# A change to a kernel

A Trainium2 kernel in raw Bass. Each change is traced through the code before it is run; then its result is given, and at the end why.

## The inputs

From the reference program:

~~~python
kernel_name = 'mk_decoder_preln_d2_seqx_r4_87e854'
~~~

The reference program's inputs, by name, type and shape:

~~~text
x: float32 [16, 256, 256]
ctx_1024: float32 [16, 256, 256]
fside_BxSxS2_0: float32 [16, 256, 256]
mask_BxS2_if1: int32 [16, 256]
L0_attn_q: float32 [256]
L0_attn_k: float32 [256]
L0_attn_log_decay: float32 [16]
L0_attn_norm_weight: float32 [256]
L0_attn_o_w: float32 [256, 256]
L0_xattn_Wq: float32 [256, 256]
L0_xattn_bq: float32 [256]
L0_xattn_Wk: float32 [256, 256]
L0_xattn_bk: float32 [256]
L0_xattn_Wv: float32 [256, 256]
L0_xattn_bv: float32 [256]
L0_xattn_Wo: float32 [256, 256]
L0_xattn_bo: float32 [256]
L0_ffn_gate_w: float32 [8, 256]
L0_ffn_w1: float32 [8, 256, 1024]
L0_ffn_b1: float32 [8, 1024]
L0_ffn_w2: float32 [8, 1024, 256]
L0_ffn_b2: float32 [8, 256]
L1_attn_ln1_g: float32 [256]
L1_attn_ln1_b: float32 [256]
L1_attn_ln2_g: float32 [256]
L1_attn_ln2_b: float32 [256]
L1_attn_time_decay: float32 [256]
L1_attn_time_first: float32 [256]
L1_attn_time_mix_k: float32 [256]
L1_attn_time_mix_v: float32 [256]
L1_attn_time_mix_r: float32 [256]
L1_attn_att_Wk: float32 [256, 256]
L1_attn_att_Wv: float32 [256, 256]
L1_attn_att_Wr: float32 [256, 256]
L1_attn_att_Wo: float32 [256, 256]
L1_attn_cm_k: float32 [256]
L1_attn_cm_r: float32 [256]
L1_attn_ffn_Wk: float32 [1024, 256]
L1_attn_ffn_Wr: float32 [256, 256]
L1_attn_ffn_Wv: float32 [256, 1024]
L1_xattn_Wq: float32 [256, 256]
L1_xattn_bq: float32 [256]
L1_xattn_Wk: float32 [256, 256]
L1_xattn_bk: float32 [256]
L1_xattn_Wv: float32 [256, 256]
L1_xattn_bv: float32 [256]
L1_xattn_Wo: float32 [256, 256]
L1_xattn_bo: float32 [256]
L1_xattn_lambda_bias: float32 []
L1_ffn_weight: float32 [256, 256]
L1_ffn_bias: float32 [256]
~~~

## The kernel

This version passes the check below. Parts that the changes do not touch are left out, as marked.

~~~python
from contextlib import ExitStack
import concourse.bass as bass
from concourse import mybir
F32 = mybir.dt.float32
BF16 = mybir.dt.bfloat16
F16 = mybir.dt.float16
FP8 = mybir.dt.float8e4
I32 = mybir.dt.int32
U32 = mybir.dt.uint32
ALU = mybir.AluOpType
ACT = mybir.ActivationFunctionType
AX = mybir.AxisListType
P = 128
B = 16
S = 256
# ... lines 16 to 25 left out
HEAD = 1
class Chain:
    def __init__(self, eng, sem):
        self.eng, self.sem, self.n = eng, sem, 0
    def done(self, ins):
        self.n += 1
        return ins.then_inc(self.sem, 1)
    def wait(self):
        self.eng.wait_ge(self.sem, self.n)
    def close(self):
        self.wait()
        self.eng.sem_clear(self.sem)
        self.n = 0
def wait_alone(eng, stood, *waits):
    for sem, n in waits:
        eng.wait_ge(sem, n + HEAD)
    eng.sem_inc(stood, 1)
# ... lines 43 to 59 left out
def layer_norm_stats(dve, chain, src, stats, aggr, measured):
    for t in range(TB):
        chain.done(dve.bn_stats(stats[:, t, :], src(t)))
    chain.wait()
    for t in range(TB):
        last = dve.bn_aggr(aggr[:, t, :], stats[:, t, :])
# ... lines 66 to 72 left out
        last = dve.tensor_scalar(out(t), src(t), aggr[:, t, 0:1], rstd[:, t:t + 1], ALU.subtract, ALU.mult)
# ... lines 74 to 79 left out
    after = 1 if ahead == 1 else 3
# ... lines 81 to 93 left out
class Phase:
# ... lines 95 to 114 left out
    def block(self):
        self.nc.all_engine_barrier()
        for sem in self.sems:
            if sem not in self.no_head:
                self.nc.sync.sem_inc(sem, HEAD)
# ... lines 120 to 125 left out
def decay_attention(nc, ins, X, x):
    with Phase(nc, "dec") as ph:
# ... lines 128 to 278 left out
        def _(dve):
# ... lines 280 to 284 left out
            chain.wait()
# ... lines 286 to 331 left out
def cross_attention(nc, ins, X, layer, causal):
# ... lines 333 to 335 left out
    with Phase(nc, f"xa{layer}") as ph:
# ... lines 337 to 383 left out
        names = ("loaded_w loaded_c ident_ready turned freed consts cast ones_set "
                 "measured var_eps rstd_ready normed turned_c turned_x x_ready c_ready k_proj k_read q_proj q_read v_proj v_read "
                 "q_ready k_ready v_ready off_ready neg_ready scored shifted exped p_turned p_copied_a p_copied_v pv sums_read sums_turned "
                 "o_ready turned_o oT_ready y_ready y_read y_biased added chain_v chain_a chain_p stood_v stood_p").split()
        (loaded_w, loaded_c, ident_ready, turned, freed, consts, cast, ones_set,
         measured, var_eps, rstd_ready, normed, turned_c, turned_x, x_ready, c_ready, k_proj, k_read, q_proj, q_read, v_proj, v_read,
         q_ready, k_ready, v_ready, off_ready, neg_ready, scored, shifted, exped, p_turned, p_copied_a, p_copied_v, pv, sums_read, sums_turned,
         o_ready, turned_o, oT_ready, y_ready, y_read, y_biased, added, chain_v, chain_a, chain_p, stood_v, stood_p) = (
# ... lines 392 to 438 left out
        def _(pool):
# ... lines 440 to 447 left out
            chain.wait()
# ... lines 449 to 451 left out
            chain.wait()
# ... lines 453 to 455 left out
            chain.wait()
            pool.sem_inc(ones_set, 1)
            def prepare(b, h, s):
# ... lines 459 to 467 left out
                pool.sem_inc(stood_p, 1)
# ... lines 469 to 479 left out
            def finish_values(b, s):
# ... lines 481 to 485 left out
                chain.wait()
# ... lines 487 to 748 left out
        def _(dve):
# ... lines 750 to 772 left out
            def finish_queries(b, s):
# ... lines 774 to 778 left out
                chain.wait()
# ... lines 780 to 793 left out
            if low:
                chain.done(dve.tensor_copy(rows_d[:, :, :], rows[:, :, :]))
                chain.done(dve.tensor_copy(q_r[:, 0, 0:2 * DC], flat(cols[:, :, :])))
                chain.wait()
                chain.done(dve.tensor_copy(flat(cols_d[:, :, :]), q_r[:, 0, 0:2 * DC]))
            else:
                chain.wait()
# ... lines 801 to 804 left out
            chain.wait()
            dve.sem_inc(consts, 1)
# ... lines 807 to 815 left out
            def normalise(t, done):
# ... lines 817 to 819 left out
                chain.wait()
# ... lines 821 to 826 left out
            for b, h, s in turns(dve, drain=True):
                for n in range(UNITS):
                    if at(b, B) and n > LAST:
                        break
                    if not at(b, B):
                        t = n // PAIRS
                        if n == 0:
                            dve.wait_ge(neg_ready, b + 1 + HEAD)
                            dve.sem_inc(stood_v, 1)
                        if live(b, n - RB):
                            wait_alone(dve, stood_v, (scored, UNITS * b + n + 1), (exped, UNITS * b + n - RB + 1))
# ... lines 838 to 887 left out
def experts_ffn(nc, ins, X, place_i, wt, rows_out):
    tokens = nc.dram_tensor("moe_tokens", (B * S, D), F32, kind="Internal").ap()
    with Phase(nc, "moe") as ph:
# ... lines 891 to 923 left out
        before = ph.sb("before", [P, NT, E])
# ... lines 925 to 957 left out
        s_ = {n: ph.own(n) if n.startswith(OWN) else ph.sem(n) for n in names}
# ... lines 959 to 997 left out
        def _(pool):
# ... lines 999 to 1006 left out
            chain.wait()
# ... lines 1008 to 1012 left out
            chain.wait()
# ... lines 1014 to 1016 left out
            chain.wait()
            pool.sem_inc(s_["set_up"], 1)
# ... lines 1019 to 1155 left out
        def _(dve):
            chain = Chain(dve, s_["chain_v"])
            def step(ins_):
                chain.done(ins_)
                chain.wait()
# ... lines 1161 to 1199 left out
            chain.wait()
            dve.sem_inc(s_["gap_ready"], 1)
# ... lines 1202 to 1214 left out
            chain.wait()
# ... lines 1216 to 1261 left out
                dve.wait_ge(s_["gT_turned"], j + 1 + HEAD)
                dve.tensor_copy(gT[:, r % 2, :, 0:tiles(j) * P], p_t[:, 0:width].rearrange("p (c n) -> p c n", c=DC)).then_inc(s_["gT_ready"], 1)
            read_rows(0, 0)
            for j, r, i in groups(dve):
                e = expert_of(dve, j)
                if not isinstance(j, int) or j < NG - 1:
                    read_rows(j + 1, (r + 1) % RING)
                dve.wait_ge(s_["y_ready"], j + 1 + HEAD)
                if earlier(j, 2):
                    dve.wait_ge(kept[r % 2], 16 * (RING // 2 * i + r // 2) + HEAD)
                for t in range(tiles(j)):
                    last = dve.tensor_tensor(gy[:, r % 2, t, :], p_y[:, t * D:(t + 1) * D], b2[:, bass.ds(e, 1), :].rearrange("p a d -> p (a d)"), ALU.add)
                last.then_inc(s_["gy_ready"], 1)
            dve.wait_ge(s_["gy_ready"], NG + HEAD)
def ended(b):
    return isinstance(b, int) and b == B
def time_channel_mix(nc, ins, X, place_i, wt, rows_out):
    L = "L1_attn_"
    with Phase(nc, "mix") as ph:
        ident = ph.sb("ident", [P, P])
        minus_half = ph.sb("minus_half", [P, 2, TB])
        w_nat = ph.sb("w_nat", [P, 5, DC, D])
        fk_nat = ph.sb("fk_nat", [P, HC, D])
        fv_nat = ph.sb("fv_nat", [P, DC, HID])
        w = ph.sb("w", [P, 5, DC, D])
        fk = ph.sb("fk", [P, DC, HID])
        fv = ph.sb("fv", [P, HC, D])
        vec_names = ("ln1_g", "ln1_b", "ln2_g", "ln2_b", "time_mix_k", "time_mix_v", "time_mix_r",
                     "cm_k", "cm_r", "time_decay", "time_first")
        vec = ph.sb("vec", [P, len(vec_names), DC])
        at = {n: i for i, n in enumerate(vec_names)}
        def col(n, c):
            return vec[:, at[n], c:c + 1]
        fade = ph.sb("fade", [P, DC])
        decay = ph.sb("decay", [P, DC])
        minus_first = ph.sb("minus_first", [P, DC])
        stats = ph.sb("stats", [P, 2, TB, 6])
        aggr = ph.sb("aggr", [P, 2, TB, 2])
        scale_x = ph.sb("scale_x", [P, 2, TB])
        shift_x = ph.sb("shift_x", [P, 2, TB])
        mean_x = ph.sb("mean_x", [P, TB])
        scale_z = ph.sb("scale_z", [P, TB])
        shift_z = ph.sb("shift_z", [P, TB])
        mean_z = ph.sb("mean_z", [P, TB])
        Y = ph.sb("Y", [P, NT, D])
        which = ph.sb("which", [P, 2, 2, TB], U32)
        got = ph.sb("got", [P, 2, 2, TB, D])
        yn = ph.sb("yn", [P, TB, D])
        zn = ph.sb("zn", [P, TB, D])
        xa = ph.sb("xa", [P, DC, S + 1])
        xc = ph.sb("xc", [P, DC, S + 1])
        dif = ph.sb("dif", [P, DC, S])
        dif2 = ph.sb("dif2", [P, DC, S])
        mixed = ph.sb("mixed", [P, 3, DC, S])
        mixed2 = ph.sb("mixed2", [P, 2, DC, S])
        run = ph.sb("run", [P, DC, S + 1])
        num = ph.sb("num", [P, DC, S + 1])
        den = ph.sb("den", [P, DC, S + 1])
        lead = ph.sb("lead", [P, DC, S])
        vals = ph.sb("vals", [P, DC, S])
        keep = ph.sb("keep", [P, 2, DC, S])
        read = ph.sb("read", [P, 2, DC, S])
        fall, gain = keep[:, 0, :, :], keep[:, 1, :, :]
        e_old, e_new = read[:, 0, :, :], read[:, 1, :, :]
        gain_v = ph.sb("gain_v", [P, DC, S])
        th = ph.sb("th", [P, DC, S])
        a = ph.sb("a", [P, DC, S])
        a2 = ph.sb("a2", [P, DC, S])
        a3 = ph.sb("a3", [P, DC, S])
        inv = ph.sb("inv", [P, DC, S])
        gated = ph.sb("gated", [P, DC, S])
        mixed_out = ph.sb("mixed_out", [P, DC, S])
        hid = ph.sb("hid", [P, HC, S])
        hid_sq = ph.sb("hid_sq", [P, HC, S])
        th2 = ph.sb("th2", [P, TB, D])
        g = ph.sb("g", [P, TB, D])
        p_t = ph.ps("p_t")
        p_k, p_v, p_r = ph.ps("p_k"), ph.ps("p_v"), ph.ps("p_r")
        p_h = [ph.ps(f"p_h{i}") for i in range(2)]
        p_kv, p_y = ph.ps("p_kv"), ph.ps("p_y")
# ... lines 1342 to 1348 stand in the diff
        fetched = [ph.own(f"loaded_got{s}") for s in range(2)]
        block = ph.block()
        n_blocks = (5 * 4 + 16 + 16) // 4
        def since(b, n):
            return not isinstance(b, int) or b >= n
        @block.sync
        def _(sp):
            for n, m in enumerate(("att_Wk", "att_Wv", "att_Wr", "att_Wo", "ffn_Wr")):
                sp.dma_start(w_nat[:, n, :, :], ins[L + m].rearrange("(c p) d -> p c d", p=P)).then_inc(s_["loaded"], 16)
            sp.dma_start(fk_nat[:, :, :], ins[L + "ffn_Wk"].rearrange("(c p) d -> p c d", p=P)).then_inc(s_["loaded"], 16)
            sp.dma_start(fv_nat[:, :, :], ins[L + "ffn_Wv"].rearrange("(c p) d -> p c d", p=P)).then_inc(s_["loaded"], 16)
            with nc.allow_non_contiguous_dma(reason="vectors of 256 numbers"):
                for n, m in enumerate(vec_names):
                    sp.dma_start(vec[:, n, :], columns(ins[L + m])).then_inc(s_["loaded"], 16)
        n_loads = 7 + len(vec_names)
        @block.gpsimd
        def _(pool):
            make_identity(pool, ident[:, :], s_["ident_ready"])
            chain = Chain(pool, s_["chain_p"])
            chain.done(pool.memset(minus_half[:, :, :], -0.5))
            chain.done(pool.memset(xa[:, :, 0:1], 0.0))
            chain.done(pool.memset(xc[:, :, 0:1], 0.0))
            chain.done(pool.memset(run[:, :, 0:1], -1e38))
            chain.done(pool.memset(num[:, :, 0:1], 0.0))
            chain.done(pool.memset(den[:, :, 0:1], 0.0))
            chain.wait()
            pool.sem_inc(s_["set_up"], 1)
            chain.close()
            def roots_x(n):
                wait_alone(pool, s_["stood_p"], (s_["measured_x"], n + 1))
                pool.tensor_tensor(scale_x[:, :, :], scale_x[:, :, :], minus_half[:, :, :], ALU.pow).then_inc(s_["root_x"], 1)
                wait_alone(pool, s_["stood_p"], (s_["root_x"], n + 1))
                pool.tensor_tensor(shift_x[:, :, :], scale_x[:, :, :], mean_x[:, :].unsqueeze(1).broadcast_to([P, 2, TB]),
                                   ALU.mult).then_inc(s_["scaled_x"], 1)
            def roots_z(b):
                wait_alone(pool, s_["stood_p"], (s_["measured_z"], b + 1))
                pool.tensor_tensor(scale_z[:, :], scale_z[:, :], minus_half[:, 0, :], ALU.pow).then_inc(s_["root_z"], 1)
                wait_alone(pool, s_["stood_p"], (s_["root_z"], b + 1))
                pool.tensor_tensor(shift_z[:, :], scale_z[:, :], mean_z[:, :], ALU.mult).then_inc(s_["scaled_z"], 1)
            def weigh(n):
                pool.wait_ge(s_["keep_ready"], n + 1 + HEAD)
                pool.wait_ge(s_["vals_ready"], n + 1 + HEAD)
                if since(n, 1):
                    pool.wait_ge(s_["scans_ready"], n + HEAD)
                pool.tensor_tensor(gain_v[:, :, :], gain, vals[:, :, :], ALU.mult).then_inc(s_["gain_v_ready"], 1)
            def change(n):
                pool.wait_ge(s_["xa_ready"], n + 1 + HEAD)
                if since(n, 1):
                    pool.wait_ge(s_["mixed_ready"], 3 * n + HEAD)
# ... lines 1398 to 1409 stand in the diff
                pool.tensor_tensor(a2[:, :, :], e_old, num[:, :, 0:S], ALU.mult).then_inc(s_["part_b"], 1)
                pool.wait_ge(s_["part_b"], n + 1 + HEAD)
                pool.tensor_tensor(a[:, :, :], a[:, :, :], a2[:, :, :], ALU.add).then_inc(s_["part_c"], 1)
            def add_y(b):
                pool.wait_ge(s_["x_ready"], TB * b + TB + HEAD)
                pool.tensor_tensor(X[:, bass.ds(TB * b, TB), :], X[:, bass.ds(TB * b, TB), :], Y[:, bass.ds(TB * b, TB), :], ALU.add).then_inc(s_["with_y"], 1)
            def add_g(b):
                wait_alone(pool, s_["stood_p"], (s_["g_ready"], b + 1), (s_["with_y"], b + 1))
                pool.tensor_tensor(X[:, bass.ds(TB * b, TB), :], X[:, bass.ds(TB * b, TB), :], g[:, :, :], ALU.add).then_inc(s_["added"], 1)
            def fetch(n, s):
                if since(n, 2):
                    wait_alone(pool, s_["stood_p"], (s_["combined"], n - 1))
                pool.tensor_copy(which[:, s, :, :], place_i[:, :, bass.ds(TB * n, TB)]).then_inc(s_["which_ready"], 1)
                wait_alone(pool, s_["stood_p"], (s_["which_ready"], n + 1))
                for k in range(2):
                    for t in range(TB):
                        pool.indirect_dma_start(got[:, s, k, t, :], None, rows_out,
                                                bass.IndirectOffsetOnAxis(ap=which[:, s, k, t:t + 1], axis=0)).then_inc(fetched[s], 16)
            fetch(0, 0)
            fetch(1, 1)
            roots_x(0)
            change(0)
            fetch(2, 0)
            weigh(0)
            roots_x(1)
            denominator(0)
            numerator(0)
            change(1)
            for b, h, s in turns(pool, drain=True, ahead=2):
                if not ended(b):
                    roots_z(b)
                if has_next(b):
                    weigh(b + 1)
                if has_next(b, 2):
                    roots_x(b + 2)
                if has_next(b):
                    denominator(b + 1)
                if has_next(b, 2):
                    change(b + 2)
                if has_next(b):
                    numerator(b + 1)
                if not first(b):
                    add_g(b - 1)
                if not ended(b):
                    add_y(b)
                if has_next(b, 3):
                    fetch(b + 3, 1 - s)
        @block.tensor
        def _(pe):
            pe.wait_ge(s_["loaded"], 16 * n_loads)
            pe.wait_ge(s_["ident_ready"], 2 + HEAD)
            blocks = [w_nat[:, n, ot, ct * P:(ct + 1) * P] for n in range(5) for ct in range(DC) for ot in range(DC)]
            blocks += [fk_nat[:, ot, ct * P:(ct + 1) * P] for ct in range(DC) for ot in range(HC)]
            blocks += [fv_nat[:, ot, ct * P:(ct + 1) * P] for ct in range(HC) for ot in range(DC)]
            transpose_blocks(pe, blocks, banks, ident[:, :], s_["turned"], s_["freed"])
            pe.wait_ge(s_["freed"], n_blocks + HEAD)
            pe.wait_ge(s_["consts"], 1 + HEAD)
            def turn(src, bank, done):
                for c in range(DC):
                    for t in range(TB):
                        last = pe.transpose(bank[:, c * S + t * P:c * S + (t + 1) * P], src[:, t, c * P:(c + 1) * P], ident[:, :])
                last.then_inc(done, 1)
            def project(n, m):
                bank = (p_k, p_v, p_r)[m]
                read_by = (s_["lead_ready"], s_["vals_ready"], s_["th_ready"])[m]
                pe.wait_ge(s_["mixed_ready"], 3 * n + m + 1 + HEAD)
                if since(n, 1):
                    pe.wait_ge(read_by, n + HEAD)
                for oc in range(DC):
                    for ic in range(DC):
                        last = pe.matmul(bank[:, oc * S:(oc + 1) * S], w[:, m, ic, oc * P:(oc + 1) * P], mixed[:, m, ic, :],
                                         start=(ic == 0), stop=(ic == DC - 1))
                last.then_inc(s_["projected"], 1)
            def attend(b):
                pe.wait_ge(s_["out_ready"], b + 1 + HEAD)
                if since(b, 1):
                    pe.wait_ge(s_["th2_ready"], b + HEAD)
                for t in range(TB):
                    for ic in range(DC):
                        last = pe.matmul(p_y[:, t * D:(t + 1) * D], mixed_out[:, ic, t * P:(t + 1) * P], w[:, 3, ic, :],
# ... lines 1490 to 1501 left out
            def turn_x(n, m):
                pe.wait_ge(s_["yn_ready"], n + 1 + HEAD)
                if m is not None:
                    pe.wait_ge(s_["xc_ready"], m + HEAD)
                turn(yn, p_t, s_["turned_x"])
            turn_x(0, None)
            for m in range(3):
                project(0, m)
            pe.wait_ge(s_["xa_ready"], 1 + HEAD)
            turn_x(1, None)
            for b, h, s in turns(pe, drain=True, ahead=2):
                if has_next(b):
                    project(b + 1, 0)
                if not ended(b):
                    attend(b)
                if has_next(b):
                    project(b + 1, 1)
                    project(b + 1, 2)
                if not first(b):
                    values_out(b - 1, 0)
                if not ended(b):
                    pe.wait_ge(s_["zn_ready"], b + 1 + HEAD)
                    pe.wait_ge(s_["xa_ready"], (b + 2 if has_next(b) else B) + HEAD)
                    turn(zn, p_t, s_["turned_m"])
                if not first(b):
                    values_out(b - 1, 1)
                if has_next(b, 2):
                    turn_x(b + 2, b + 1)
                if ended(b):
                    break
                pe.wait_ge(s_["mixed2_ready"], 2 * b + 1 + HEAD)
                for t in range(TB):
                    for ic in range(DC):
                        last = pe.matmul(p_y[:, t * D:(t + 1) * D], mixed2[:, 1, ic, t * P:(t + 1) * P], w[:, 4, ic, :],
                                         start=(ic == 0), stop=(ic == DC - 1))
                last.then_inc(s_["r2_ready"], 1)
                pe.wait_ge(s_["mixed2_ready"], 2 * b + 2 + HEAD)
                for m in range(HC // 2):
                    pe.wait_ge(s_["relu_ready"], HC // 2 * b + max(m - 1, 0) + HEAD)
                    for k in range(2):
                        for ic in range(DC):
                            last = pe.matmul(p_h[m % 2][:, k * S:(k + 1) * S], fk[:, ic, (2 * m + k) * P:(2 * m + k + 1) * P], mixed2[:, 0, ic, :],
                                             start=(ic == 0), stop=(ic == DC - 1))
                    last.then_inc(s_["hidden"], 1)
        @block.scalar
        def _(act):
            act.wait_ge(s_["loaded"], 16 * n_loads)
            act.wait_ge(s_["set_up"], 1 + HEAD)
            dests = [(flat(w[:, n, :, :]), 0.5 if n == 3 else 1.0) for n in range(5)]
            dests += [(fk[:, ct, g4 * 512:(g4 + 1) * 512], 1.0) for ct in range(DC) for g4 in range(2)]
            dests += [(flat(fv[:, 2 * g2:2 * g2 + 2, :]), 0.5) for g2 in range(HC // 2)]
            for n, (dest, by) in enumerate(dests):
                act.wait_ge(s_["turned"], n + 1 + HEAD)
                act.activation(dest, banks[n % len(banks)][:, :], ACT.Copy, scale=by).then_inc(s_["freed"], 1)
            act.activation(fade[:, :], vec[:, at["time_decay"], :], ACT.Exp).then_inc(s_["freed"], 1)
            act.wait_ge(s_["consts"], 1 + HEAD)
            def norm_x(n, k, out, done):
                for t in range(TB):
                    last = act.activation(out(t), tile_of(X, n, t), ACT.Identity, scale=scale_x[:, k, t:t + 1], bias=shift_x[:, k, t:t + 1])
                last.then_inc(done, 1)
            def norm_in(n):
                act.wait_ge(s_["scaled_x"], n + 1 + HEAD)
                if since(n, 1):
                    act.wait_ge(s_["turned_x"], n + HEAD)
                norm_x(n, 1, lambda t: yn[:, t, :], s_["yn_ready"])
            def norm_base(n):
                norm_x(n, 0, lambda t: tile_of(Y, n, t), s_["y_ready"])
            def read_input(n):
                act.wait_ge(s_["turned_x"], n + 1 + HEAD)
                if since(n, 1):
                    act.wait_ge(s_["mixed_ready"], 3 * n + HEAD)
                for c in range(DC):
                    last = act.activation(xa[:, c, 1:S + 1], p_t[:, c * S:(c + 1) * S], ACT.Identity, scale=col("ln1_g", c), bias=col("ln1_b", c))
                last.then_inc(s_["xa_ready"], 1)
            def read_values(n):
                act.wait_ge(s_["projected"], 3 * n + 2 + HEAD)
                if since(n, 1):
                    act.wait_ge(s_["part_c"], n + HEAD)
                act.activation(flat(vals[:, :, :]), p_v[:, :], ACT.Copy).then_inc(s_["vals_ready"], 1)
            def gate(n):
                act.wait_ge(s_["projected"], 3 * n + 3 + HEAD)
                if since(n, 1):
                    act.wait_ge(s_["out_ready"], n + HEAD)
                act.activation(flat(th[:, :, :]), p_r[:, :], ACT.Tanh, scale=0.5).then_inc(s_["th_ready"], 1)
            def powers(n, pair, before, above, below, part, done):
# ... lines 1587 to 1592 stand in the diff
                last.then_inc(part, 1)
                wait_alone(act, s_["stood_a"], (part, n + 1))
                act.activation(pair[:, :, :, :], pair[:, :, :, :], ACT.Exp, scale=-1.0).then_inc(done, 1)
            def keep_powers(n):
                powers(n, keep, s_["scans_ready"], lambda c: fade[:, c:c + 1], lambda c: decay[:, c:c + 1], s_["keep_lead"], s_["keep_ready"])
            def read_powers(n):
                powers(n, read, s_["part_c"], lambda c: col("time_first", c), lambda c: minus_first[:, c:c + 1], s_["read_lead"], s_["read_ready"])
            norm_in(0)
            norm_base(0)
            read_input(0)
            keep_powers(0)
            read_values(0)
            gate(0)
            read_powers(0)
            norm_in(1)
            norm_base(1)
            read_input(1)
            for b, h, s in turns(act, ahead=2):
                if has_next(b):
                    keep_powers(b + 1)
                    read_values(b + 1)
                act.wait_ge(s_["scaled_z"], b + 1 + HEAD)
                if since(b, 1):
                    act.wait_ge(s_["turned_m"], b + HEAD)
                for t in range(TB):
                    last = act.activation(zn[:, t, :], tile_of(Y, b, t), ACT.Identity, scale=scale_z[:, t:t + 1], bias=shift_z[:, t:t + 1])
                last.then_inc(s_["zn_ready"], 1)
                if has_next(b):
                    gate(b + 1)
                act.wait_ge(s_["turned_m"], b + 1 + HEAD)
                if since(b, 1):
                    act.wait_ge(s_["mixed2_ready"], 2 * b + HEAD)
                for c in range(DC):
                    last = act.activation(xc[:, c, 1:S + 1], p_t[:, c * S:(c + 1) * S], ACT.Identity, scale=col("ln2_g", c), bias=col("ln2_b", c))
                last.then_inc(s_["xc_ready"], 1)
                if has_next(b):
                    read_powers(b + 1)
                if has_next(b, 2):
                    norm_in(b + 2)
                    norm_base(b + 2)
                    read_input(b + 2)
                act.wait_ge(s_["r2_ready"], b + 1 + HEAD)
                if since(b, 1):
                    act.wait_ge(s_["g_ready"], b + HEAD)
                act.activation(flat(th2[:, :, :]), p_y[:, :], ACT.Tanh, scale=0.5).then_inc(s_["th2_ready"], 1)
                for m in range(HC // 2 + 1):
                    if m < HC // 2:
                        act.wait_ge(s_["hidden"], HC // 2 * b + m + 1 + HEAD)
                        act.activation(flat(hid[:, 2 * m:2 * m + 2, :]), p_h[m % 2][:, :], ACT.Relu).then_inc(s_["relu_ready"], 1)
                    if m == 0 and since(b, 1):
                        act.wait_ge(s_["kv_ready"], b + HEAD)
                    if m > 0:
                        act.wait_ge(s_["relu_ready"], HC // 2 * b + m + HEAD)
                        act.activation(hid_sq[:, 2 * m - 2:2 * m, :], hid[:, 2 * m - 2:2 * m, :], ACT.Square).then_inc(s_["squared"], 1)
        @block.vector
        def _(dve):
            chain = Chain(dve, s_["chain_v"])
            dve.wait_ge(s_["freed"], n_blocks + 1 + HEAD)
            chain.done(dve.tensor_scalar(decay[:, :], fade[:, :], -1.0, None, ALU.mult))
            chain.done(dve.tensor_scalar(minus_first[:, :], vec[:, at["time_first"], :], -1.0, None, ALU.mult))
            chain.wait()
            dve.sem_inc(s_["consts"], 1)
            chain.close()
            def mix(out, name, src, change, done):
                for c in range(DC):
                    last = dve.scalar_tensor_tensor(out[:, c, :], change[:, c, :], col(name, c), src[:, c, 0:S], ALU.mult, ALU.add)
                last.then_inc(done, 1)
            def combine(n, s, h):
                dve.wait_ge(fetched[s], 64 * h + 64)
                for k in range(2):
                    for t in range(TB):
                        last = dve.scalar_tensor_tensor(tile_of(X, n, t), got[:, s, k, t, :], wt[:, k, bass.ds(TB * n + t, 1)],
                                                        tile_of(X, n, t), ALU.mult, ALU.add)
                        chain.done(last)
                    chain.wait()
                dve.sem_inc(s_["combined"], 1)
            def centre(src, k):
                for t in range(TB):
                    chain.done(dve.bn_stats(stats[:, k, t, :], src(t)))
                chain.wait()
                for t in range(TB):
                    chain.done(dve.bn_aggr(aggr[:, k, t, :], stats[:, k, t, :]))
                chain.wait()
            def measure_x(n):
                centre(lambda t: tile_of(X, n, t), 0)
                if since(n, 1):
                    wait_alone(dve, s_["stood_v"], (s_["y_ready"], n))
                dve.tensor_scalar(scale_x[:, 0, :], aggr[:, 0, :, 1], LN_EPS, None, ALU.add)
                dve.tensor_scalar(scale_x[:, 1, :], aggr[:, 0, :, 1], 1.0 + LN_EPS, LN_EPS * LN_EPS, ALU.mult, ALU.add)
                dve.tensor_scalar(mean_x[:, :], aggr[:, 0, :, 0], -1.0, None, ALU.mult).then_inc(s_["measured_x"], 1)
            def mix_time(n):
                dve.wait_ge(s_["dif_ready"], n + 1 + HEAD)
                for m, nm in enumerate(("time_mix_k", "time_mix_v", "time_mix_r")):
                    if since(n, 1):
                        dve.wait_ge(s_["projected"], 3 * n - 2 + m + HEAD)
                    mix(mixed[:, m, :, :], nm, xa, dif, s_["mixed_ready"])
            kk = p_k[:, :].rearrange("p (c n) -> p c n", c=DC)
            def run_max(n):
                dve.wait_ge(s_["projected"], 3 * n + 1 + HEAD)
                for c in range(DC):
                    last = dve.tensor_tensor_scan(run[:, c, 1:S + 1], decay[:, c:c + 1].broadcast_to([P, S]), kk[:, c, :], -1e38, ALU.add, ALU.max)
                last.then_inc(s_["run_ready"], 1)
                dve.wait_ge(s_["run_ready"], n + 1 + HEAD)
                if since(n, 1):
                    dve.sem_inc(s_["stood_v"], 1)
                    wait_alone(dve, s_["stood_v"], (s_["keep_lead"], n), (s_["read_lead"], n))
                dve.tensor_tensor(lead[:, :, :], kk, run[:, :, 0:S], ALU.subtract).then_inc(s_["lead_ready"], 1)
            def run_sums(n):
# ... lines 1701 to 1710 stand in the diff
                    dve.wait_ge(s_["part_b"], n + HEAD)
                for c in range(DC):
# ... lines 1713 to 1719 stand in the diff
                dve.sem_inc(s_["stood_v"], 1)
                dve.wait_ge(s_["part_c"], n + 1 + HEAD)
                chain.done(dve.scalar_tensor_tensor(flat(gated[:, :, :]), flat(th[:, :, :]), 1.0, flat(a[:, :, :]), ALU.add, ALU.mult))
                chain.wait()
                if since(n, 1):
                    dve.wait_ge(s_["att_ready"], n + HEAD)
                dve.tensor_tensor(mixed_out[:, :, :], gated[:, :, :], inv[:, :, :], ALU.mult).then_inc(s_["out_ready"], 1)
            def close_batch(b):
                wait_alone(dve, s_["stood_v"], (s_["kv_ready"], b + 1), (s_["th2_ready"], b + 1))
                if since(b, 1):
                    dve.wait_ge(s_["added"], b + HEAD)
                dve.scalar_tensor_tensor(flat(g[:, :, :]), flat(th2[:, :, :]), 1.0, p_kv[:, :], ALU.add, ALU.mult).then_inc(s_["g_ready"], 1)
            combine(0, 0, 0)
            measure_x(0)
            mix_time(0)
            run_max(0)
            combine(1, 1, 0)
            measure_x(1)
            run_sums(0)
            invert(0)
            finish_time(0)
            mix_time(1)
            chain.close()
            for b, h, s in turns(dve, drain=True, ahead=2):
                if has_next(b):
                    run_max(b + 1)
                if not ended(b):
                    wait_alone(dve, s_["stood_v"], (s_["att_ready"], b + 1), (s_["y_ready"], b + 1))
                    for t in range(TB):
                        dve.tensor_tensor(tile_of(Y, b, t), p_y[:, t * D:(t + 1) * D], tile_of(Y, b, t), ALU.add).then_inc(s_["x_ready"], 1)
                    wait_alone(dve, s_["stood_v"], (s_["x_ready"], TB * b + TB))
                    centre(lambda t: tile_of(Y, b, t), 1)
                    if since(b, 1):
                        wait_alone(dve, s_["stood_v"], (s_["zn_ready"], b))
                    dve.tensor_scalar(scale_z[:, :], aggr[:, 1, :, 1], LN_EPS, None, ALU.add)
                    dve.tensor_scalar(mean_z[:, :], aggr[:, 1, :, 0], -1.0, None, ALU.mult).then_inc(s_["measured_z"], 1)
                if has_next(b, 2):
                    combine(b + 2, s, h + 1)
                    measure_x(b + 2)
                if has_next(b):
                    run_sums(b + 1)
                if not ended(b):
                    dve.wait_ge(s_["xc_ready"], b + 1 + HEAD)
                    chain.done(dve.tensor_tensor(dif2[:, :, :], xc[:, :, 1:S + 1], xc[:, :, 0:S], ALU.subtract))
                    chain.wait()
                    if since(b, 1):
                        wait_alone(dve, s_["stood_v"], (s_["r2_ready"], b), (s_["hidden"], HC // 2 * b))
                    for m, nm in ((1, "cm_r"), (0, "cm_k")):
                        mix(mixed2[:, m, :, :], nm, xc, dif2, s_["mixed2_ready"])
                if not first(b):
                    close_batch(b - 1)
                if has_next(b):
                    invert(b + 1)
                if has_next(b, 2):
                    mix_time(b + 2)
                if has_next(b):
                    finish_time(b + 1)
                chain.close()
            dve.wait_ge(s_["added"], B + HEAD)
def float8_ffn(nc, ins, X, out):
    FAR = 128.0
    with Phase(nc, "ffn") as ph:
        ident = ph.sb("ident", [P, P])
        ident_b = ph.sb("ident_b", [P, P], BF16)
        minus_half = ph.sb("minus_half", [P, TB])
        w_nat = ph.sb("w_nat", [P, DC, D])
        near8 = ph.sb("near8", [P, DC, D], FP8)
        far8 = ph.sb("far8", [P, DC, D], FP8)
        near = ph.sb("near", [P, DC, D])
        far = ph.sb("far", [P, DC, D])
        is_far = ph.sb("is_far", [P, DC, D])
        w_q = ph.sb("w_q", [P, DC, D], BF16)
        wt = ph.sb("wt", [P, DC, D], BF16)
        bias = ph.sb("bias", [P, D])
        stats = ph.sb("stats", [P, TB, 6])
        aggr = ph.sb("aggr", [P, TB, 2])
        rstd = ph.sb("rstd", [P, TB])
        xn = ph.sb("xn", [P, TB, D])
        x8 = ph.sb("x8", [P, TB, D], FP8)
        xq = ph.sb("xq", [P, 2, TB, D], BF16)
# ... lines 1800 to 1806 left out
        s_ = {n: ph.own(n) if n.startswith(OWN) else ph.sem(n) for n in names}
# ... lines 1808 to 1890 left out
        def _(dve):
            chain = Chain(dve, s_["chain_v"])
            def step(ins_):
                chain.done(ins_)
                chain.wait()
# ... lines 1896 to 1908 left out
            dve.sem_inc(s_["w_ready"], 1)
# ... lines 1910 to 1912 left out
            def norm(n):
# ... lines 1914 to 1916 left out
                chain.wait()
# ... lines 1918 to 1980 left out
~~~

## The check

Each version is built for the chip and then run in the instruction-level simulator with its race detector on. The run must end, and the outputs must be finite and agree with the reference within bounds. A version can fail by a data race, a semaphore race, a deadlock, NaN or inf, wrong values, a read of memory that it has not written, or a refusal by the build. The simulator fills memory that was never written with NaN and refuses most reads of bytes that still belong to an earlier tile.

## Change 1, to the kernel above

~~~diff
--- before.py
+++ after.py
@@ -1342,7 +1342,7 @@
         banks = [p_t, p_k, p_v, p_r, p_h[0], p_h[1], p_kv, p_y]
         names = ("loaded ident_ready set_up turned freed consts measured_x root_x scaled_x measured_z root_z scaled_z "
                  "yn_ready y_ready zn_ready turned_x xa_ready dif_ready mixed_ready projected run_ready lead_ready keep_lead read_lead "
-                 "keep_ready read_ready vals_ready th_ready gain_v_ready den_ready scans_ready den_part denom_ready part_a part_b part_c "
+                 "keep_ready read_ready vals_ready th_ready gain_v_ready scans_ready denom_ready part_a part_b part_c "
                  "out_ready att_ready x_ready turned_m xc_ready mixed2_ready r2_ready th2_ready hidden relu_ready squared kv_ready g_ready "
                  "with_y added which_ready combined chain_v chain_p stood_v stood_p stood_a").split()
         s_ = {n: ph.own(n) if n.startswith(OWN) else ph.sem(n) for n in names}
@@ -1398,12 +1398,8 @@
                 pool.tensor_tensor(dif[:, :, :], xa[:, :, 1:S + 1], xa[:, :, 0:S], ALU.subtract).then_inc(s_["dif_ready"], 1)
             def denominator(n):
                 pool.wait_ge(s_["read_ready"], n + 1 + HEAD)
-                pool.wait_ge(s_["den_ready"], n + 1 + HEAD)
                 if since(n, 1):
                     pool.wait_ge(s_["out_ready"], n + HEAD)
-                pool.tensor_tensor(a3[:, :, :], e_old, den[:, :, 0:S], ALU.mult).then_inc(s_["den_part"], 1)
-                pool.wait_ge(s_["den_part"], n + 1 + HEAD)
-                pool.tensor_tensor(a3[:, :, :], a3[:, :, :], e_new, ALU.add).then_inc(s_["denom_ready"], 1)
                 pool.tensor_tensor(a[:, :, :], e_new, vals[:, :, :], ALU.mult).then_inc(s_["part_a"], 1)
             def numerator(n):
                 pool.wait_ge(s_["scans_ready"], n + 1 + HEAD)
@@ -1587,6 +1583,8 @@
                 act.wait_ge(s_["lead_ready"], n + 1 + HEAD)
                 if since(n, 1):
                     act.wait_ge(before, n + HEAD)
+                    if pair is read:
+                        act.wait_ge(s_["denom_ready"], n + HEAD)
                 for c in range(DC):
                     act.activation(pair[:, 0, c, :], lead[:, c, :], ACT.Relu, bias=above(c))
                     last = act.activation(pair[:, 1, c, :], lead[:, c, :], ACT.Relu, scale=-1.0, bias=below(c))
@@ -1701,10 +1699,9 @@
                 dve.wait_ge(s_["keep_ready"], n + 1 + HEAD)
                 if since(n, 1):
                     dve.sem_inc(s_["stood_v"], 1)
-                    dve.wait_ge(s_["den_part"], n + HEAD)
                 for c in range(DC):
                     last = dve.tensor_tensor_scan(den[:, c, 1:S + 1], fall[:, c, :], gain[:, c, :], 0.0, ALU.mult, ALU.add)
-                last.then_inc(s_["den_ready"], 1)
+                chain.done(last)
                 dve.wait_ge(s_["gain_v_ready"], n + 1 + HEAD)
                 if since(n, 1):
                     dve.sem_inc(s_["stood_v"], 1)
@@ -1713,7 +1710,14 @@
                     last = dve.tensor_tensor_scan(num[:, c, 1:S + 1], fall[:, c, :], gain_v[:, c, :], 0.0, ALU.mult, ALU.add)
                 last.then_inc(s_["scans_ready"], 1)
             def invert(n):
-                dve.wait_ge(s_["denom_ready"], n + 1 + HEAD)
+                dve.wait_ge(s_["read_ready"], n + 1 + HEAD)
+                dve.sem_inc(s_["stood_v"], 1)
+                chain.wait()
+                chain.done(dve.tensor_tensor(a3[:, :, :], e_old, den[:, :, 0:S], ALU.mult))
+                chain.wait()
+                chain.done(dve.tensor_tensor(a3[:, :, :], a3[:, :, :], e_new, ALU.add))
+                chain.wait()
+                dve.sem_inc(s_["denom_ready"], 1)
                 chain.done(dve.reciprocal(inv[:, :, :], a3[:, :, :]))
             def finish_time(n):
                 dve.wait_ge(s_["th_ready"], n + 1 + HEAD)
~~~

### Trace

1. The diff, hunk by hunk.
 - Names: `den_ready` and `den_part` leave the list; `denom_ready` stays.
 - Pool `denominator`: two waits and both `a3` instructions go. The `read_ready` and `out_ready` waits and the `a` product remain.
 - Scalar `powers`: for `pair is read`, a wait on `denom_ready` at n + HEAD is added.
 - Vector `run_sums`: the `den_part` wait goes, and the last den scan now increments `chain_v`.
 - Vector `invert`: waits `read_ready`, computes `a3` in two steps, increments `denom_ready`, then takes the reciprocal. Buffers: `den`, `read`, `a3`, `inv`.

2. Names. Does any printed line still use a removed semaphore? The uses of `s_["den_ready"]` were Pool's wait and the scan's increment; those of `s_["den_part"]` were Pool's increment and wait and the `run_sums` wait. All are deleted. `denom_ready` now has one incrementer (Vector, in `invert`) and one waiter (Scalar). Lines 1490 to 1501 are left out and belong to the tensor engine's attend and values functions. `block()` gives `denom_ready` its HEAD of 1, unless it is in the unseen `no_head`; the old code waited on it with HEAD, so the count base fits.

3. Pool `denominator`. Is `vals` ready at `a = e_new * vals`? Pool runs `weigh(n)`, which waits `vals_ready` at n + 1 + HEAD, before `denominator(n)` both in the prologue and in the loop. Is `a` free? Its last reader is `gated` in `finish_time(n-1)`, and `out_ready` at n + HEAD comes after that. Both close. `numerator` still waits `part_b`, which follows `part_a` in Pool's program order on the same partitions, so the last addition reads a finished `a`; each Q7 core handles its own 16 partitions.

4. Does `den` column 0 exist for Vector? Pool writes it with `memset(den[:, :, 0:1], 0.0)` and raises `set_up` after `chain.wait()`. Vector has no printed wait on `set_up`. Scalar waits `set_up` at 1 + HEAD before its first copy, and its copies raise `freed`; Vector begins with `dve.wait_ge(s_["freed"], n_blocks + 1 + HEAD)`. That chain puts the memset before every Vector read of `den`.

5. The den scan to the product, on one engine. The Trainium skill warns that Vector's DRAIN does not make a same-engine read after write safe, so a semaphore is needed. `chain.done(last)` covers the last of the DC scans, and Vector is strict FIFO. `invert` does `chain.wait()` before reading `den`.
 Prologue: `combine(1)` and `measure_x(1)` leave a count k, already waited; `run_sums(0)` makes it k+1; `invert(0)` waits k+1. Product k+2, waited; sum k+3, waited; reciprocal k+4. `finish_time(0)` adds `gated` as k+5 and waits. Then `chain.close()` clears with nothing outstanding.

6. Middle trip, b = 5. `run_sums(6)` adds one to the chain. The `dif2` step adds one and waits for both. `invert(6)` waits again, adds two waited steps and the reciprocal; `finish_time(6)` waits. The trip ends in `chain.close()`, so a rolled iteration starts from zero each time. Last trips: at b = 15 `has_next` is false, so neither `run_sums` nor `invert` runs and no stray increment remains. Only Vector increments and waits on this semaphore, so no other increment can meet its waits.

7. Overwriting `den`. With `den_part` gone, what keeps `run_sums(n)` off the reader? The reader is now the product in `invert(n-1)`, on Vector itself, followed by its `chain.wait()`. At b = 5, `run_sums(6)` comes after `invert(5)` of trip 4, whose wait has passed. `num` keeps its `part_b` wait, and `gain_v` its own.

8. Overwriting `read`. Readers of `e_old` and `e_new` are Pool's `a` and `a2` and now Vector's two instructions. `read_powers(n)` waits `part_c` at n + HEAD, which follows both Pool reads, and `denom_ready` at n + HEAD. For n = 1 the target is 2: HEAD plus the increment of `invert(0)`. For n = 6 it is 7: HEAD plus the six of `invert(0)` to `invert(5)`.
 Does that increment mean completion? A sequencer instruction does not wait for engine work, but `dve.sem_inc(s_["denom_ready"], 1)` stands behind a `chain.wait()` for the sum's own increment. It therefore follows both reads. `pair is read` compares the very object that `read_powers` passes, and is false for `keep`. For n = 0 nothing is waited, and nothing has read yet.

9. Overwriting `inv` and `a3`. Formerly `denom_ready` carried Pool's wait on `out_ready`, protecting `inv` from the reciprocal of n while `mixed_out` of n-1 read it. Is that order lost? `invert(n)` waits `read_ready` at n + 1 + HEAD. Scalar raises this in `read_powers(n)`, and issues `gate(n)` earlier in the same trip; `gate(n)` waits `out_ready` at n + HEAD. Scalar's program order carries it, so `mixed_out` of n-1 has ended first. For `a3`, the reciprocal of n-1 was put on the chain and waited in `finish_time(n-1)`. Both are ordered.

10. Circular waits. Scalar at `read_powers(6)` needs `lead_ready` from `run_max(6)` at the top of Vector's trip 5, `part_c` from `numerator(5)`, and `denom_ready` from `invert(5)` in trip 4. None lies behind the present `invert(6)`. Vector's `invert(6)` needs `read_ready` 7 + HEAD. Before that Scalar passes `gate(6)`, needing `out_ready` for 5 (trip 4), and `xc_ready`, needing `turned_m`, which rests on `zn`, on `measured_z` and on `xa_ready`. All of Vector's contributions come earlier, in trip 5 or before. The old `invert` already lay behind `read_ready` through Pool, so this adds no backward edge. Pool loses two waits and can only run sooner.
 In the prologue, `invert(0)` needs `read_powers(0)`, which needs only `run_max(0)`.

11. Legality and values. `tensor_tensor` on SBUF operands `[P, DC, S]`, fp32, all starting at partition 0, so the two-quadrant hang does not arise. The in-place sum has exactly matching patterns. Operands are the old product and sum on Vector, so values agree up to fp32 rounding. No buffer grows.

12. Weighing. No fault has followed from any step. The riskiest new access is Vector's read of `e_old` and `e_new` against Scalar's rewrite, closed by `act.wait_ge(s_["denom_ready"], n + HEAD)` together with the `chain.wait()` before the increment. Next is `inv`, which is ordered only through `gate(n)`. The remaining doubt is how the detector treats that longer path. The forecast is that the version passes.

Verdict before the run: it passes the check (chance of passing: 91 in 100).

### Result

The version passed the check. It also gave the right result on a Trainium2 chip.

## Why change 1 passed

A near version failed with a data race:

~~~text
RaceCondition: Single-core race (core 0)
READ(mix_den) without proper synchronization with prior op WRITE(mix_den) which is DVE instruction #2066, but this READ is only synchronized with DVE instructions through #2062.
Prior Instruction I-10439 : DVE TensorScalarPtr wait:S[mix_keep_ready]>=2 out=[dt.float32@mix_den_set+1:[[514, 128], [1, 256]]] in=[dt.float32@mix_keep_set:[[1024, 128], [1, 256]], 0, dt.float32@mix_keep_set+512:[[1024, 128], [1, 256]]] op0=AluOpType.mult reverse0=False op1=AluOpType.add reverse1=False apply_transpose=False is_tensor_scalar_addr=False is_scalar_tensor_tensor=True is_tensor_tensor_scan=True negate_second_output=False 
[cut]
~~~

From that version to this one:

~~~diff
--- before.py
+++ after.py
@@ -1713,4 +1713,5 @@
                 dve.wait_ge(s_["read_ready"], n + 1 + HEAD)
                 dve.sem_inc(s_["stood_v"], 1)
+                chain.wait()
                 chain.done(dve.tensor_tensor(a3[:, :, :], e_old, den[:, :, 0:S], ALU.mult))
                 chain.wait()
~~~

The product in `invert` reads `den`, which the scans in `run_sums` write, and both now run on Vector. Before the change Pool read it, behind `den_ready`. The Trainium skill's VectorE page says that the DRAIN does not make a same-engine read after write safe. The order therefore rests on `chain.done(last)` and the `chain.wait()` just before the product.

The near version lacks only that wait. Its message names a Vector write to `mix_den`, #2066, with `wait:S[mix_keep_ready]>=2`. That is `n + 1 + HEAD` for n = 0, and the output at `mix_den_set+1` is the scan for c = 0. The reader is cut off; likely it is the product in `invert(0)`, since in the prologue `invert(0)` follows `run_sums(0)` directly. In the loop the wait after `dif2` already covers the scans, so the new line matters first in the prologue.

Two more `chain.wait()` calls put both reads of `read` before `denom_ready`, and Scalar waits for that before it rewrites the pair. For n = 6 the target is 7. The reciprocal into `inv` follows `mixed_out` of n-1 through `gate(n)`, which waits `out_ready` at n + HEAD before `read_ready` can rise. The near version was not shown run on a chip.

The trace in hindsight. Step 5 decided it: it placed the hazard at the den scan and product and counted k+1 to k+5, which the code confirms. Step 6 rightly found the loop's earlier wait after `dif2`. Step 12 is false in "`inv`, which is ordered only through `gate(n)`": a second printed path exists. In trip 5 `attend(5)` waits `out_ready` at 6 + HEAD, the tensor engine then turns `zn` and raises `turned_m`, Scalar raises `xc_ready`, and Vector waits for it before `invert(6)`. The pass shows that the detector accepts the order on `inv`, but not by which path. Step 2 noted the unseen `no_head` and the left-out lines 1490 to 1501; step 6 took the meaning of `turns` and `has_next` from their use, since their bodies are left out.

To carry over. When a product moves onto the engine that writes its operand, check that a wait that covers that write, or an explicit drain, stands between the write and the read, in the prologue as well as in the loop, where another wait may cover it by chance.
